# A change to a kernel

A Trainium2 kernel in raw Bass. Each change is traced through the code before it is run; then its result is given, and at the end why.

## The inputs

From the reference program:

~~~python
kernel_name = 'mk_seq_postln_d1_jaxref_r8_6379e1'
_drawn_inputs = setup_inputs
def setup_inputs(seed: int=0):
    np.random.seed(seed)
    _w = jnp.asarray
    def _L0_attn_setup():
        import jax, jax.numpy as jnp
        import numpy as np
        B, S, D_MODEL = (4, 256, 128)
        NUM_HEADS, HEAD_DIM = (16, 64)
        EPS = 1e-06
        key = jax.random.key(seed)
        ks = jax.random.split(key, 6)
        hd = NUM_HEADS * HEAD_DIM
        scale_in = 1.0 / np.sqrt(D_MODEL)
        scale_hd = 1.0 / np.sqrt(hd)
        return {'x': jax.random.normal(ks[0], (B, S, D_MODEL), dtype=jnp.float32), 'w_q': jax.random.normal(ks[1], (D_MODEL, hd), dtype=jnp.float32) * scale_in, 'w_k': jax.random.normal(ks[2], (D_MODEL, hd), dtype=jnp.float32) * scale_in, 'w_v': jax.random.normal(ks[3], (D_MODEL, hd), dtype=jnp.float32) * scale_in, 'w_proj': jax.random.normal(ks[4], (hd, D_MODEL), dtype=jnp.float32) * scale_hd, 'b_proj': jax.random.normal(ks[5], (D_MODEL,), dtype=jnp.float32) * 0.01, 'ln_gamma': jnp.ones((D_MODEL,), dtype=jnp.float32), 'ln_beta': jnp.zeros((D_MODEL,), dtype=jnp.float32)}
    _L0_attn_in = _L0_attn_setup()
    def _L0_ffn_setup():
        import jax, jax.numpy as jnp
        import numpy as np
        DIM = 128
        HIDDEN = 384
        SCALE = 1.0 / 127.0
        def _dequant(w_int, dtype):
            return w_int.astype(dtype) * jnp.asarray(SCALE, dtype)
        key = jax.random.key(seed)
        k_x, k_g, k_u, k_d = jax.random.split(key, 4)
        x = jax.random.normal(k_x, (4, 256, DIM), dtype=jnp.float32)
        w_gate = jax.random.randint(k_g, (HIDDEN, DIM), -127, 128, dtype=jnp.int32)
        w_up = jax.random.randint(k_u, (HIDDEN, DIM), -127, 128, dtype=jnp.int32)
        w_down = jax.random.randint(k_d, (DIM, HIDDEN), -127, 128, dtype=jnp.int32)
        return {'x': x, 'w_gate': w_gate, 'w_up': w_up, 'w_down': w_down}
    _L0_ffn_in = _L0_ffn_setup()
    _d = {'L0_attn_x': _L0_attn_in['x'], 'L0_attn_w_q': _L0_attn_in['w_q'], 'L0_attn_w_k': _L0_attn_in['w_k'], 'L0_attn_w_v': _L0_attn_in['w_v'], 'L0_attn_w_proj': _L0_attn_in['w_proj'], 'L0_attn_b_proj': _L0_attn_in['b_proj'], 'L0_attn_ln_gamma': _L0_attn_in['ln_gamma'], 'L0_attn_ln_beta': _L0_attn_in['ln_beta'], 'L0_ffn_w_gate': _L0_ffn_in['w_gate'], 'L0_ffn_w_up': _L0_ffn_in['w_up'], 'L0_ffn_w_down': _L0_ffn_in['w_down']}
    _x0 = _d['L0_attn_x']
    _d['L0_attn_x'] = jax.random.normal(jax.random.fold_in(jax.random.key(seed), 1), (4, 1024, 128), dtype=_x0.dtype)
    del _x0
    return _d
def setup_inputs(seed=0):
    import zlib
    import numpy as np
    out = dict(_drawn_inputs(seed))
    spreads = {'L0_attn_ln_gamma': (1.0, 0.2), 'L0_attn_ln_beta': (0.0, 0.1)}
    factors = {'L0_attn_b_proj': 6.191}
    for name, (base, spread) in spreads.items():
        noise = np.random.default_rng([zlib.crc32(name.encode()), seed]).standard_normal(out[name].shape)
        drawn = base * np.exp(spread * noise) if base else spread * noise
        out[name] = jnp.asarray(drawn.astype(out[name].dtype))
    for name, factor in factors.items():
        out[name] = (out[name] * factor).astype(out[name].dtype)
    return out
~~~

## The kernel

This version passes the check below. Parts that the changes do not touch are left out, as marked.

~~~python
from contextlib import ExitStack
import concourse.bass as bass
from concourse import mybir
F32 = mybir.dt.float32
F16 = mybir.dt.float16
I32 = mybir.dt.int32
ALU = mybir.AluOpType
# ... lines 8 to 13 stand in the diff
    HD = w_q.shape[1]
    HIDDEN = w_gate.shape[0]
    DH = 64
    T = B * S
    TILES = T // 128
    KT = S // 128
    PB = HD // 128
    PAIRS = B * PB
    HB = HIDDEN // 128
    GROUP = 512
    GT = GROUP // 128
    GROUPS = T // GROUP
    STEPS = 2 * KT
    RING = KT
    ADDS = KT - 1
    W_SCALE = 64.0
    Q_SCALE = DH ** -0.5 / W_SCALE
    MAXJ = 2 * KT
    HALF = KT
    assert D == 128 and S == 1024 and DH * 2 == 128 and PB == 8
    with ExitStack() as ctx:
        def sb(name, shape, dt):
            return ctx.enter_context(nc.sbuf_tensor(name, shape, dt))
        def sem(name):
            return ctx.enter_context(nc.semaphore(name))
        x_tok = sb("x_tok", [128, T], F32)
        y_tok = sb("y_tok", [128, T], F32)
        x_split = sb("x_split", [128, B, 2, S], F16)
        w_split = sb("w_split", [128, PB, 6, 128], F16)
        sil_space = sb("sil_space", [128, GROUP], F32)
        wp_slot = [sb(f"wp_slot{s}", [128, D], F32) for s in range(2)]
        q_hi = [sb(f"q_hi{s}", [128, S], F16) for s in range(2)]
        q_lo = [sb(f"q_lo{s}", [128, S], F16) for s in range(2)]
# ... lines 47 to 52 stand in the diff
        sum_split = sb("sum_split", [128, 2, 2, 2, GROUP], F16)
        o_raw = [sb(f"o_raw{s}", [128, S], F32) for s in range(2)]
        o_norm = sb("o_norm", [128, S], F32)
        row_sum = sb("row_sum", [128, GROUP], F32)
        row_inv = sb("row_inv", [128, S], F32)
        sum_t = sb("sum_t", [128, 2, S // 128], F32)
        inv_t = sb("inv_t", [128, 2, S // 128], F32)
        inv_dram = nc.dram_tensor("inv_dram", [2, S], F32)
        tile_max = [sb(f"tile_max{c}", [128, KT, 2], F32) for c in range(2)]
        max16 = sb("max16", [128, 64], F16)
        max_rows = [sb(f"max_rows{c}", [KT, 128], F16) for c in range(2)]
        ident = sb("ident", [128, 128], F32)
        neg_ident = sb("neg_ident", [128, 128], F16)
        ones = sb("ones", [128, 128], F16)
        b_all = sb("b_all", [128, D], F32)
        gamma_all = sb("gamma_all", [128, D], F32)
        beta_all = sb("beta_all", [128, D], F32)
        wg_split = sb("wg_split", [128, 2, HB, 128], F16)
        wu_split = sb("wu_split", [128, 2, HB, 128], F16)
        wd_t = sb("wd_t", [128, HB, 128], F32)
        stage = probs[:, :, :, :].rearrange("p r h n -> p (r h n)")
# ... lines 74 to 78 left out
        sil = [sil_a[:, 0:GROUP], sil_a[:, GROUP:2 * GROUP], sil_space[:, :]]
        h_all = w_split[:, :, :, :].rearrange("p j k n -> p (j k n)").bitcast(F32)
        h_buf = [h_all[:, s * HB * GROUP:(s + 1) * HB * GROUP] for s in range(2)]
        x1_hi = [a[0][:, 0:GROUP] for a in (k_hi, m_tile)]
        x1_lo = [a[0][:, GROUP:2 * GROUP] for a in (k_hi, m_tile)]
        spare = x_split[:, :, :, :].rearrange("p b l n -> p (b l n)").bitcast(F32)
        r2_buf, out_buf = ([spare[:, (2 * k + s) * GROUP:(2 * k + s + 1) * GROUP] for s in range(2)] for k in range(2))
# ... lines 86 to 93 left out
        ps = ctx.enter_context(nc.psum_tensor("ps", [128, 4096], F32))
        bank = [ps[:, k * 512:(k + 1) * 512] for k in range(8)]
        ring_ps = [ps[:, s * S:(s + 1) * S] for s in range(2)]
# ... lines 97 to 106 left out
        gate_ps = bank[0:2 * HB:2]
        up_ps = bank[1:2 * HB:2]
# ... lines 109 to 115 left out
        padded = sem("padded")
# ... lines 117 to 137 left out
        m_here = [sem(f"m_here{s}") for s in range(2)]
# ... lines 139 to 146 left out
        max_scores = sem("max_scores")
        row_max = sem("row_max")
# ... lines 149 to 151 left out
        scores = sem("scores")
# ... lines 153 to 184 left out
        h_ready = sem("h_ready")
# ... lines 186 to 194 left out
        RING_USERS = ["K", "Q", "V", "S0", "S1", "S2", "S3", "S4", "S5", "S6", "S7", "SPREAD", "S8", "S9", "S10", "S11",
                      "S12", "S13", "S14", "S15"]
        def ring_of(user):
            return ring_ps[RING_USERS.index(user) % 2]
        def ring_before(user, absent):
            at = RING_USERS.index(user) - 2
            while at >= 0 and RING_USERS[at] in absent:
                at -= 2
            return RING_USERS[at] if at >= 0 else None
        def couple_of(m):
            return couple_ps[(m + m // HALF) % 2]
# ... lines 206 to 216 left out
        def adds_to(step):
            return step // KT * ADDS + max(step % KT, 1)
        block = ctx.enter_context(nc.Block())
        class Pair:
# ... lines 221 to 228 left out
            def second(self, n, more=0):
                if isinstance(self.i, int):
                    return (2 * self.i + self.off) // 2 * n + more
                key = ("half", n)
                if key not in self.kept:
                    self.kept[key] = self.eng.snap(self.i * n)
                return self.kept[key] + (self.off // 2 * n + more)
# ... lines 236 to 243 left out
            def batch_cols(self):
                if isinstance(self.i, int):
                    b = (2 * self.i + self.off) // PB
                    return slice(b * S, (b + 1) * S)
                return bass.ds(self.eng.snap((self.i + self.off // 2) // (PB // 2) * S), S)
            def cols(self):
                if isinstance(self.i, int):
                    g = 2 * self.i + self.off
                    return slice(g * GROUP, (g + 1) * GROUP)
                return bass.ds(self.times(GROUP), GROUP)
# ... lines 254 to 263 left out
            def parity(self):
# ... lines 265 to 274 left out
        def _(sp):
            for s in range(2):
                sp.sem_inc(out_free[s], 16)
            def load_x(b):
                sp.dma_start(x_tok[:, b * S:(b + 1) * S].rearrange("p (t d) -> p t d", d=D), x_t[b])\
                  .then_inc(x_loaded[b], 16)
            load_x(0)
            sp.dma_start(w0_stage[:, 2, :], w_v[:, 0:128]).then_inc(w0v_loaded, 16)
            for k, w in ((1, w_k), (0, w_q), (2, w_v)):
                sp.dma_start(w_stage[k], w).then_inc(qkv_loaded[k], 16)
            for k, w in enumerate((w_gate, w_up)):
                sp.dma_start(ffn_int[k].rearrange("p (j d) -> p j d", d=D), w.rearrange("(j p) d -> p j d", p=128))\
                  .then_inc(ffn_loaded, 16)
            sp.dma_start(ffn_int[2], w_down).then_inc(ffn_loaded, 16)
            for vec, all_ in ((b_proj, b_all), (ln_gamma, gamma_all), (ln_beta, beta_all)):
                sp.dma_start(all_[:, :], vec.rearrange("(a n) -> a n", a=1).to_broadcast([128, D]))\
# ... lines 291 to 293 left out
            def fetch_wp(m):
                if m >= 2:
                    sp.wait_ge(projected, m - 1)
                sp.dma_start(wp_slot[m % 2][:, :], w_proj[m % PB * 128:(m % PB + 1) * 128, :])\
                  .then_inc(wp_here[m % 2], 16)
            def fetch_sums(q):
                sp.wait_ge(sum_kept, q + 1)
                if q:
                    sp.wait_ge(inverted, q)
                for c in range(2):
                    for h in range(2):
                        row = SUM_ROWS[c][h].start
                        sp.dma_start(sum_t[ROWS[c], h, :], row_sum[row:row + 1, :].rearrange("a (p t) -> a p t", p=64))\
                          .then_inc(sum_t_here, 16)
            def spread_inverse(q):
                sp.wait_ge(inverted, q + 1)
                if q:
                    sp.wait_ge(inv_here, 32 * q)
                sp.dma_start(inv_dram.rearrange("h (p t) -> p h t", p=128), inv_t[:, :, :]).then_inc(inv_in_dram, 16)
                sp.wait_ge(inv_in_dram, 16 * (q + 1))
                if q:
                    sp.wait_ge(o_normed, q)
                for h in range(2):
                    sp.dma_start(row_inv[ROWS[h], :], inv_dram[h:h + 1, :].to_broadcast([64, S]))\
                      .then_inc(inv_here, 16)
# ... lines 319 to 331 stand in the diff
                if p >= 1:
                    fetch_wp(p - 1)
                place_max(p, 1)
                if p >= 1:
                    fetch_sums(p - 1)
                    spread_inverse(p - 1)
                if n <= LAST:
                    place_max(n, 0)
            fetch_wp(LAST)
            fetch_sums(LAST)
            spread_inverse(LAST)
            for g in range(GROUPS - 1):
                sp.wait_ge(out_ready, g + 1)
                sp.dma_start(out_g[g], split_tiles(out_buf[g % 2])).then_inc(out_free[g % 2], 16)
            for half, ready in ((1, last_ready), (0, out_ready)):
                tiles = slice(half * GT // 2, (half + 1) * GT // 2)
                sp.wait_ge(ready, GROUPS if half == 0 else 1)
                sp.dma_start(out_g[GROUPS - 1][:, tiles, :], split_tiles(out_buf[1])[:, tiles, :]).then_inc(out_free[1], 16)
            sp.wait_ge(out_free[0], 16 + 16 * (GROUPS // 2))
            sp.wait_ge(out_free[1], 32 + 16 * (GROUPS // 2))
        @block.gpsimd
        def _(pool):
# ... lines 354 to 358 left out
            pool.memset(ones[:, :], 1.0).then_inc(consts, 1)
# ... lines 360 to 369 left out
            over = [128, KT, D]
            for b in range(B):
                pool.wait_ge(x_loaded[b], 16)
                pool.tensor_tensor(split_tiles(y_tok[:, b * S:(b + 1) * S]), split_tiles(x_tok[:, b * S:(b + 1) * S]),
# ... lines 374 to 376 left out
            pool.tensor_tensor(split_tiles(x_tok[:, 0:S]), split_tiles(x_tok[:, 0:S]),
                               beta_all[:, :].unsqueeze(1).to_broadcast(over), ALU.add).then_inc(y_begun, 1)
            def pair(p, behind, last):
                batch, step = prepare_step(p)
                for c in range(2):
                    for kt in range(1, KT):
                        done = c * ADDS + kt
                        heads = slice(0, 1 if last and done > SHARED else 2)
                        tot = prob_sum[p.parity][:, c, heads, :]
                        pool.wait_ge(exped, p.times(STEPS, c * KT + kt + 1))
                        if kt == 1 and behind == 2:
                            pool.wait_ge(sum_low, p.times(2, -2))
                        if kt == 1:
# ... lines 390 to 393 left out
                        pool.tensor_tensor(tot, a, probs[:, kt, heads, :], ALU.add).then_inc(summed, 1)
                        if done == 2 and step in (1, 5):
                            rstd_of(2 * batch, 2, step // 5)
            def rstd_of(g, count, k):
                both = slice(g % 2, g % 2 + count)
# ... lines 399 to 411 left out
            def add_x(g):
                cols = slice(g * GROUP, (g + 1) * GROUP)
# ... lines 414 to 436 left out
        def _(act):
# ... lines 438 to 442 left out
                act.wait_ge(w_scaled, at + 1)
                act.activation(w_split[:, 1:, 2 * k, :], w_stage[k].rearrange("p (j n) -> p j n", n=128)[:, 1:, :],
                               ACT.Copy).then_inc(w_high, 1)
            def split_x(b):
                act.wait_ge(x_turned, b + 1)
                act.activation(x_split[:, b, 0, :], x_ps[b], ACT.Copy).then_inc(x_high, 1)
            def keep_q(n, src):
                act.wait_ge(q_proj, n.times(1, 1))
                act.activation(q_hi[n.parity][:, :], src, ACT.Copy, scale=Q_SCALE).then_inc(q_high, 1)
            def keep_k(n, src, first=False):
                act.wait_ge(k_proj, n.times(1, 1))
                if not first:
                    act.wait_ge(scores, n.times(STEPS, -STEPS))
                act.activation(k_hi[n.parity][:, :], src, ACT.Copy, scale=1 / W_SCALE).then_inc(k_high, 1)
            def keep_v(n, src, first=False):
                act.wait_ge(v_proj, n.times(1, 1))
                if not first:
                    act.wait_ge(weighed, n.times(STEPS, -STEPS))
                act.activation(v_slot[n.parity][:, :, :], src.rearrange("p (t n) -> p t n", n=128), ACT.Copy,
                               scale=1 / W_SCALE).then_inc(v_kept, 1)
            def keep_max_rows(n, c):
# ... lines 464 to 470 stand in the diff
                old = step - RING
                if old >= 0:
                    act.wait_ge(weighed, p.times(STEPS, old + 1))
                    act.wait_ge(summed, p.times(2 * ADDS, adds_to(old)))
                    if last:
                        act.wait_ge(summed_late, adds_to(old))
                elif not first:
                    act.wait_ge(weighed, p.times(STEPS, old + 1))
                    act.wait_ge(summed, p.times(2 * ADDS, adds_to(old + STEPS) - 2 * ADDS))
                act.activation(probs[:, step % KT, :, :], ring_of(f"S{step}").rearrange("p (h n) -> p h n", h=2),
                               ACT.Exp).then_inc(exped, 1)
            def keep_o(q, c, first):
                act.wait_ge(weighed, q.times(STEPS, (c + 1) * KT))
                if not first and c == 0:
                    act.wait_ge(o_normed, q.times(1, -1))
                act.activation(o_raw[q.parity][:, c * GROUP:(c + 1) * GROUP], o_ps[c], ACT.Copy).then_inc(o_kept, 1)
            def split_sum(q, c, last=False):
                act.wait_ge(summed, q.times(2 * ADDS, (c + 1) * ADDS))
                if last:
                    act.wait_ge(summed_late, (c + 1) * ADDS)
                if not q.begin:
                    act.wait_ge(sum_spread, q.times(1))
                act.activation(sum_split[:, 0, c, :, :], prob_sum[q.parity][:, c, :, :], ACT.Copy).then_inc(sum_high, 1)
            def keep_sum(q, src, first):
# ... lines 495 to 497 left out
                act.activation(row_sum[:, :], src[:, 0:GROUP], ACT.Copy).then_inc(sum_kept, 1)
# ... lines 499 to 501 left out
            for c in range(2):
                half = slice(c * GROUP, (c + 1) * GROUP)
# ... lines 504 to 507 left out
            low, high = slice(0, GROUP), slice(GROUP, 2 * GROUP)
# ... lines 509 to 526 left out
            def pair(p, behind, last):
                n, q = p.step(1), p.step(-1)
                first = behind == 0
                batch, prepared = prepare_step(p)
                if not last:
                    keep_k(n, ring_of("K"), first)
                    if first:
                        keep_max_rows(start, 0)
                    keep_q(n, ring_of("Q"))
# ... lines 536 to 538 left out
                    if not first:
                        keep_v(n, ring_of("V"))
                if last:
                    turn_kept(0)
                for step in range(STEPS):
                    exp(p, step, first, last)
                    if step == 7 and behind:
# ... lines 546 to 550 left out
                    if step == STEPS - 1 and not last:
# ... lines 552 to 558 left out
                    if step == SPREAD_AT:
                        keep_o(p, 0, behind < 2)
                    if step == SPREAD_AT and first:
                        keep_v(n, ring_of("SPREAD"), True)
                    if step == SPREAD_AT and behind:
                        keep_sum(q, ring_of("SPREAD"), behind == 1)
                    if step == SPREAD_AT and last:
                        turn_kept(1)
                if not last:
                    keep_max_rows(n, 0)
                if last:
# ... lines 570 to 572 left out
            def apply(g, k, tiles=GT):
                cols = slice(g * GROUP, (g + 1) * GROUP)
                dst = split_tiles(out_buf[g % 2] if k == 2 else y_tok[:, cols])
# ... lines 576 to 581 left out
                for t in range(tiles):
                    end = act.activation(dst[:, t, :], src[:, t, :], ACT.Identity, bias=shift[k][:, g % 2, t:t + 1],
# ... lines 584 to 588 left out
            def silu(g, j):
                act.wait_ge(gated, g * HB + j + 1)
                if g:
                    act.wait_ge(h_ready, (g - 1) * HB + j + 1)
# ... lines 593 to 613 left out
        def _(pe):
            pe.wait_ge(made, 4)
            def turn_x(b):
                pe.wait_ge(x_loaded[b], 16)
                for t in range(KT):
                    cols = slice((b * KT + t) * D, (b * KT + t + 1) * D)
                    mm = pe.transpose(x_ps[b][:, t * 128:(t + 1) * 128], x_tok[:, cols], ident[:, :])
                mm.then_inc(x_turned, 1)
            def turn_ffn(k):
                for j in range(HB):
                    mm = pe.transpose(ffn_ps[k][:, j * 128:(j + 1) * 128], ffn_f[k][:, j * 128:(j + 1) * 128],
                                      ident[:, :])
                mm.then_inc(ffn_turned, 1)
            def project(w, x_hl, k, dst, done):
                for t in range(3):
                    project_pass(w, x_hl, k, dst, t, done)
            def project_pass(w, x_hl, k, dst, t, done):
                wp, xp = ((2 * k, 1), (2 * k + 1, 0), (2 * k, 0))[t]
                for c in range(2):
                    mm = pe.matmul(dst[:, c * 512:(c + 1) * 512], w[:, wp, :], x_hl[:, xp, c * 512:(c + 1) * 512],
                                   start=t == 0, stop=t == 2)
                if t == 2:
                    mm.then_inc(done, 1)
            def project_values(w, x_hl, dst):
                for t in range(KT):
                    for i, (wp, xp) in enumerate(((4, 1), (5, 0), (4, 0))):
                        mm = pe.matmul(dst[:, t * 128:(t + 1) * 128], x_hl[:, xp, t * 128:(t + 1) * 128],
                                       w[:, wp, :], start=i == 0, stop=i == 2)
                mm.then_inc(v_proj, 1)
            def ring_free(p, user, absent):
                n, q, r = p.step(1), p.step(-1), p.step(-2)
                before = ring_before(user, absent)
                if before is None:
                    if not p.begin:
                        pe.wait_ge(exped, p.times(STEPS, RING_USERS.index(user) % 2 - 1))
                elif before == "K":
                    pe.wait_ge(k_low, n.times(1, 1))
                elif before == "V":
                    pe.wait_ge(v_kept, n.times(1, 1))
                elif before == "SPREAD" and p.begin:
                    pe.wait_ge(v_kept, 2)
                elif before == "SPREAD":
                    pe.wait_ge(sum_kept, q.times(1, 1))
                elif before == "Q":
                    pe.wait_ge(q_low, n.times(1, 1))
                else:
                    pe.wait_ge(exped, p.times(STEPS, int(before[1:]) + 1))
            def max_tiles(n, m):
                qt, half = m // 2, m % 2
                if m == 0:
                    pe.wait_ge(q_high, n.times(1, 1))
                    pe.wait_ge(k_high, n.times(1, 1))
                    pe.wait_ge(row_max, n.times(MAXJ))
                    if 2 <= n.number <= B:
                        pe.wait_ge(x_low, n.number - 1)
                if m == 1:
                    pe.wait_ge(o_kept, n.times(2, -1))
                    pe.wait_ge(m_rows, n.times(2))
                if m == HALF:
                    pe.wait_ge(row_max, n.times(MAXJ, HALF))
                    if n.number == LAST:
                        pe.wait_ge(x1_low, 1)
                    if n.number == 0:
                        pe.wait_ge(v_kept, 1)
                        pe.wait_ge(ffn_kept, 3)
                if m == HALF + 1:
                    pe.wait_ge(m_rows, n.times(2, 1))
                    if n.number == 0:
                        pe.wait_ge(ffn_low, 2)
                    if n.number >= 1:
                        pe.wait_ge(o_kept, n.times(2))
                    if n.number >= 2:
                        pe.wait_ge(y_added, n.times(1, -1))
                if m % HALF >= 2:
                    pe.wait_ge(row_max, n.times(MAXJ, m - 1))
                for h in range(2):
                    mm = pe.matmul(couple_of(m)[:, h * 512:(h + 1) * 512], q_hi[n.parity][ROWS[h], qt * 128:(qt + 1) * 128],
                                   k_hi[n.parity][ROWS[h], half * 512:(half + 1) * 512], start=True, stop=True)
                mm.then_inc(max_scores, 1)
            def turn_max(n, c):
                pe.wait_ge(m_joined, n.times(2, c + 1))
                pe.matmul(turned_ps[c][0:64, 0:128], max16[:, :], neg_ident[:, :], start=True, stop=True)\
                  .then_inc(m_turned, 1)
            def score(p, step, absent):
# ... lines 698 to 717 stand in the diff
                if kt == 0 and c == 0:
                    pe.wait_ge(v_kept, p.times(1, 1))
                if kt == 0 and c == 0:
                    pe.wait_ge(row_max, p.times(MAXJ, MAXJ - 1))
                if kt == 0 and c == 1:
                    pe.wait_ge(row_max, p.times(MAXJ, MAXJ if last else MAXJ + HALF - 1))
                for h in range(2):
                    mm = pe.matmul(o_ps[c][ROWS[h], :], v_slot[p.parity][:, kt, ROWS[h]], probs[:, kt, h, :],
                                   start=kt == 0, stop=kt == KT - 1)
                mm.then_inc(weighed, 1)
            def spread_sum(q, dst):
                pe.wait_ge(sum_high, q.times(2, 2))
                pe.wait_ge(sum_low, q.times(2, 2))
                for part in (1, 0):
                    for c in range(2):
                        for h in range(2):
                            mm = pe.matmul(dst[SUM_ROWS[c][h], 0:GROUP], ones[:, 0:32], sum_split[:, part, c, h, :],
                                           start=part == 1, stop=part == 0)
                mm.then_inc(sum_spread, 1)
            def project_o(q, dst):
                pe.wait_ge(o_normed, q.times(1, 1))
                pe.wait_ge(wp_here[q.parity], q.second(16, 16))
                for t in range(KT):
                    mm = pe.matmul(dst[:, t * D:(t + 1) * D], o_norm[:, t * 128:(t + 1) * 128],
                                   wp_slot[q.parity][:, :], start=True, stop=True)
                mm.then_inc(projected, 1)
            start = Pair(pe, 0, 0)
            pe.wait_ge(x_loaded[0], 16)
            for t in range(KT):
                mm = pe.transpose(x_ps[0][:, t * 128:(t + 1) * 128], x_tok[:, t * D:(t + 1) * D], ident[:, :])
                if t == KT // 2 - 1:
                    mm.then_inc(x0_turned, 1)
            mm.then_inc(x_turned, 1)
            w0, x0 = w_split[:, 0, :, :], x_split[:, 0, :, :]
            def first_project(k, dst, c, done):
                half = slice(c * 512, (c + 1) * 512)
                for t, (wp, xp) in enumerate(((2 * k, 0), (2 * k + 1, 0), (2 * k, 1))):
# ... lines 755 to 761 left out
                    mm = pe.matmul(dst[:, half], w0[:, wp, :], x0[:, xp, half], start=t == 0, stop=t == 2)
                mm.then_inc(done, 1)
            def first_couple(m):
                qt, half = m % (HALF // 2), m // (HALF // 2)
                if m >= 2:
                    pe.wait_ge(row_max, m - 1)
                for h in range(2):
                    mm = pe.matmul(couple_of(m)[:, h * 512:(h + 1) * 512], q_hi[0][ROWS[h], qt * 128:(qt + 1) * 128],
                                   k_hi[0][ROWS[h], half * 512:(half + 1) * 512], start=True, stop=True)
                mm.then_inc(max_scores, 1)
# ... lines 772 to 775 left out
            for m in range(HALF):
                if m == 0:
                    pe.wait_ge(head_kept, 2)
                if m == HALF // 2:
# ... lines 780 to 783 left out
                if m == 4:
                    pe.wait_ge(w_high, 1)
                    pe.wait_ge(w_low, 1)
                    pe.wait_ge(k_low, 1)
                if 4 <= m <= 6:
                    project_pass(w1, x0, 1, ring_of("K"), m - 4, k_proj)
                if m == 6:
                    pe.wait_ge(w_high, 2)
                    pe.wait_ge(w_low, 2)
                    pe.wait_ge(q_low, 1)
                    project_pass(w1, x0, 0, ring_of("Q"), 0, q_proj)
            project_pass(w1, x0, 0, ring_of("Q"), 1, q_proj)
            turn_max(start, 0)
            project_pass(w1, x0, 0, ring_of("Q"), 2, q_proj)
            pe.wait_ge(row_max, HALF)
            pe.wait_ge(w0_low, 2)
            project_values(w0, x0, head_v)
            pe.wait_ge(ffn_cast, 3)
            turn_ffn(0)
            pe.wait_ge(m_rows, 1)
            turn_ffn(1)
# ... lines 805 to 811 stand in the diff
                absent = ("K", "Q", "V") if last else () if behind else ("V",)
                if not last:
                    w_n, x_n = w_split[:, n.number % PB, :, :], x_split[:, n.number // PB, :, :]
                if not last and behind:
                    if n.number >= PB:
                        pe.wait_ge(x_high, n.number // PB)
                        pe.wait_ge(x_low, n.number // PB)
                    ring_free(p, "K", absent)
                    project(w_n, x_n, 1, ring_of("K"), k_proj)
                    ring_free(p, "Q", absent)
# ... lines 822 to 838 stand in the diff
                        if old in TURN_BEFORE and not (last and old >= KT):
                            turn_max((p, n)[old // KT], TURN_BEFORE[old])
                            if old < KT and 1 <= p.number < B:
                                turn_x(p.number)
                        weigh(p, old, behind == 0, last)
                    if step == SPREAD_AT and last:
                        turn(1)
                    if step == SPREAD_AT and not behind:
                        pe.wait_ge(w_high, 3)
                        pe.wait_ge(w_low, 3)
                        ring_free(p, "SPREAD", absent)
                        project_values(w_n, x_n, ring_of("SPREAD"))
                    if step == SPREAD_AT and behind:
                        ring_free(p, "SPREAD", absent)
                        spread_sum(q, ring_of("SPREAD"))
            end = Pair(pe, 0, LAST)
            def turn(g):
                pe.wait_ge(x1_ready, g + 1)
                if g:
                    pe.wait_ge(x1_low, g)
                else:
# ... lines 860 to 862 left out
                for t in range(GT):
                    tile = (g * GT + t) * D
                    mm = pe.transpose(turn_ps[:, t * 128:(t + 1) * 128], y_tok[:, tile:tile + D], ident[:, :])
                mm.then_inc(x1_turned, 1)
            def gate_up(g, j):
                if j == 0:
                    pe.wait_ge(x1_high, g + 1)
                    pe.wait_ge(x1_low, g + 1)
                if g:
                    pe.wait_ge(h_ready, (g - 1) * HB + j + 1)
                for w_t, dst in ((wg_split, gate_ps), (wu_split, up_ps)):
                    if g == 0 and j == 2 and dst is up_ps:
                        pe.wait_ge(sum_kept, PAIRS)
                    for t, (wp, x1) in enumerate(((0, x1_hi), (1, x1_hi), (0, x1_lo))):
                        mm = pe.matmul(dst[j], w_t[:, wp, j, :], x1[g % 2], start=t == 0, stop=t == 2)
                mm.then_inc(gated, 1)
            def down(g):
                pe.wait_ge(h_ready, (g + 1) * HB)
                if g:
                    pe.wait_ge(r2_ready, g)
                for t in range(GT):
                    for j in range(HB):
                        mm = pe.matmul(down_ps[:, t * D:(t + 1) * D],
                                       h_buf[g % 2][:, j * GROUP + t * 128:j * GROUP + (t + 1) * 128],
                                       wd_t[:, j, :], start=j == 0, stop=j == HB - 1)
# ... lines 888 to 895 stand in the diff
                            mm.then_inc(downed, 1)
            def groups():
                gate_up(0, 0)
                gate_up(0, 1)
                project_o(end.step(-1), beside)
                spread_sum(end, last_spread)
                pe.wait_ge(o_kept, 2 * PAIRS)
                gate_up(0, 2)
                for g in range(1, GROUPS):
                    gate_up(g, 0)
                    if g == 1:
                        pe.wait_ge(y_added, LAST)
                    if g + 1 < GROUPS:
                        turn(g + 1)
                    down(g - 1)
                    if g == 2:
                        project_o(end, late)
                    gate_up(g, 1)
                    if g == 2:
                        pe.wait_ge(y_added, PAIRS)
                    gate_up(g, 2)
                last_down(GROUPS - 1)
            over_pairs(pe, pair, lambda p: pair(p, 2, True))
            groups()
        @block.vector
# ... lines 921 to 926 stand in the diff
                dve.tensor_tensor(x_split[:, b, 1, :], x_ps[b], x_split[:, b, 0, :], ALU.subtract).then_inc(x_low, 1)
            def part_q(n, src):
                dve.wait_ge(q_high, n.times(1, 1))
                dve.scalar_tensor_tensor(out=q_lo[n.parity][:, :], in0=src, scalar=Q_SCALE, in1=q_hi[n.parity][:, :],
                                         op0=ALU.mult, op1=ALU.subtract).then_inc(q_low, 1)
            def part_k(n, src):
                dve.wait_ge(k_high, n.times(1, 1))
                dve.scalar_tensor_tensor(out=k_lo[n.parity][:, :], in0=src, scalar=1 / W_SCALE,
                                         in1=k_hi[n.parity][:, :], op0=ALU.mult, op1=ALU.subtract).then_inc(k_low, 1)
            def first_max(m):
                dve.wait_ge(max_scores, m + 1)
                dve.tensor_reduce(tile_max[0][:, m % (HALF // 2)::KT // 2, m // (HALF // 2)],
                                  couple_of(m).rearrange("p (h n) -> p h n", h=2), AX_X, ALU.max).then_inc(row_max, 1)
            def max_tiles(n, m):
                at = m % HALF
                dve.wait_ge(max_scores, n.times(MAXJ, m + 1))
                dve.tensor_reduce(tile_max[m // HALF][:, at // 2::KT // 2, at % 2],
                                  couple_of(m).rearrange("p (h n) -> p h n", h=2), AX_X, ALU.max).then_inc(row_max, 1)
# ... lines 945 to 951 stand in the diff
            def invert(q, first=False):
                dve.wait_ge(sum_t_here, q.times(64, 64))
                if not first:
                    dve.wait_ge(inv_in_dram, q.times(16))
                dve.reciprocal(inv_t[:, :, :], sum_t[:, :, :]).then_inc(inverted, 1)
            def split_sum(q, c):
                dve.wait_ge(sum_high, q.times(2, c + 1))
                dve.tensor_tensor(sum_split[:, 1, c, :, :], prob_sum[q.parity][:, c, :, :], sum_split[:, 0, c, :, :],
                                  ALU.subtract).then_inc(sum_low, 1)
            def norm_o(r, first=False):
                dve.wait_ge(inv_here, r.times(32, 32))
                dve.wait_ge(o_kept, r.times(2, 2))
                if not first:
                    dve.wait_ge(projected, r.times(1))
                dve.tensor_tensor(o_norm[:, :], o_raw[r.parity][:, :], row_inv[:, :], ALU.mult).then_inc(o_normed, 1)
            def add_y(q, src):
                dve.wait_ge(projected, q.times(1, 1))
                y = y_tok[:, q.batch_cols()]
                dve.tensor_tensor(y, src, y, ALU.add).then_inc(y_added, 1)
            start = Pair(dve, 0, 0)
            dve.wait_ge(w0_high, 1)
            dve.scalar_tensor_tensor(out=w_split[:, 0, 1:5:2, :], in0=w0_stage[:, 0:2, :], scalar=W_SCALE,
                                     in1=w_split[:, 0, 0:4:2, :], op0=ALU.mult, op1=ALU.subtract).then_inc(w0_low, 1)
            for c in range(2):
                half = slice(c * GROUP, (c + 1) * GROUP)
# ... lines 977 to 982 left out
            for m in range(HALF):
# ... lines 984 to 995 left out
            def base_x(b):
                tiles = split_tiles(x_tok[:, b * S:(b + 1) * S])
                dve.tensor_tensor(tiles, tiles, beta_all[:, :].unsqueeze(1).to_broadcast([128, KT, D]), ALU.add)\
                   .then_inc(x_based, 1)
            def pair(p, behind, last):
                n, q, r = p.step(1), p.step(-1), p.step(-2)
                batch, prepared = prepare_step(p)
                part_k(n, ring_of("K"))
                part_q(n, ring_of("Q"))
                if not behind:
# ... lines 1006 to 1008 left out
                if behind == 2:
                    add_y(r, late)
                for m in range(MAXJ):
                    max_tiles(p if m < HALF else n, (m + HALF) % MAXJ)
                    if m == 7:
                        join_max(p, 1)
                    if m == 7 and behind:
# ... lines 1016 to 1030 left out
                    if m == 11 and behind:
                        invert(q, behind == 1)
                join_max(n, 0)
                split_sum(p, 0)
                if behind:
                    norm_o(q, behind == 1)
            def last_pair(p):
# ... lines 1038 to 1040 left out
                for m in range(HALF, MAXJ):
                    max_tiles(p, m)
# ... lines 1043 to 1045 left out
                for c in range(2):
                    tot = prob_sum[p.parity][:, c, 1:2, :]
                    for kt in range(1, KT):
                        done = c * ADDS + kt
# ... lines 1050 to 1053 left out
                        dve.wait_ge(exped, p.times(STEPS, c * KT + kt + 1))
                        if kt == 1:
# ... lines 1056 to 1060 left out
                        dve.tensor_tensor(tot, a, probs[:, kt, 1:2, :], ALU.add).then_inc(summed_late, 1)
# ... lines 1062 to 1068 left out
            def stats_of(g, k):
                tiles = split_tiles(r2_buf[g % 2] if k == 2 else y_tok[:, g * GROUP:(g + 1) * GROUP])
# ... lines 1071 to 1084 left out
            def scale_gamma(b):
                tiles = split_tiles(y_tok[:, b * S:(b + 1) * S])
                dve.wait_ge(t_ready, 2 * b + 2)
                dve.tensor_tensor(tiles, tiles, gamma_all[:, :].unsqueeze(1).to_broadcast([128, KT, D]), ALU.mult)\
                   .then_inc(gamma_done, 2)
            def add_x(b):
                cols = slice(b * S, (b + 1) * S)
# ... lines 1092 to 1097 left out
            def hidden(g, j):
                dve.wait_ge(silu_done, g * HB + j + 1)
                if g >= 2:
                    dve.wait_ge(downed, g - 1)
                cols = slice(j * GROUP, (j + 1) * GROUP)
                dve.scalar_tensor_tensor(out=h_buf[g % 2][:, cols], in0=up_ps[j], scalar=1 / W_SCALE, in1=sil[j],
                                         op0=ALU.mult, op1=ALU.mult).then_inc(h_ready, 1)
            def add_x1(g):
# ... lines 1106 to 1108 left out
                dve.tensor_tensor(r2_buf[g % 2], down_ps, y_tok[:, g * GROUP:(g + 1) * GROUP], ALU.add)\
                   .then_inc(r2_ready, 1)
            def last_out(g):
                s, two = g % 2, GT // 2
                dve.wait_ge(out_ready, g - 1)
                for half in range(2):
                    tiles = slice(half * two, (half + 1) * two)
                    cols = slice(g * GROUP + half * two * D, g * GROUP + (half + 1) * two * D)
# ... lines 1117 to 1180 left out
~~~

## The check

Each version is built for the chip and then run in the instruction-level simulator with its race detector on. The run must end, and the outputs must be finite and agree with the reference within bounds. A version can fail by a data race, a semaphore race, a deadlock, NaN or inf, wrong values, a read of memory that it has not written, or a refusal by the build. The simulator fills memory that was never written with NaN and refuses most reads of bytes that still belong to an earlier tile. The race detector takes semaphore waits and drains, with what follows from them, as order. Queue order serves between TensorE's matmuls and transposes, except in the row-tile case below; on another engine it does not order a compute instruction's write after an earlier compute instruction's read, whatever the distance. It also counts as data races, when nothing orders them, two engines on one PSUM bank and 32-partition quadrant, reads included; two matmuls from different row tiles of one tiling mode into one bank and quadrant; and two Pool instructions in which different Q7 cores both read or both write the same 16 partitions, the cores being counted from each operand's start partition. A wait on an engine's compute instruction covers its earlier compute instructions. Most reads of SBUF or PSUM bytes last written under another tensor's name are refused, padding included.

## Change 1, to the kernel above

~~~diff
--- before.py
+++ after.py
@@ -8,6 +8,7 @@
 ACT = mybir.ActivationFunctionType
 AX_X = mybir.AxisListType.X
 ROWS = (slice(0, 64), slice(64, 128))
+MAX_ROWS = ((slice(0, 32), slice(64, 96)), (slice(32, 64), slice(96, 128)))
 SUM_ROWS = ((slice(0, 32), slice(32, 64)), (slice(64, 96), slice(96, 128)))
 def attention_ffn_program(nc, x, w_q, w_k, w_v, w_proj, b_proj, ln_gamma, ln_beta, w_gate, w_up, w_down, out):
     B, S, D = x.shape
@@ -47,6 +48,7 @@
         k_hi = [sb(f"k_hi{s}", [128, S], F16) for s in range(2)]
         k_lo = [sb(f"k_lo{s}", [128, S], F16) for s in range(2)]
         m_tile = [sb(f"m_tile{s}", [128, S], F16) for s in range(2)]
+        m_side = [sb(f"m_side{s}", [128, GROUP], F16) for s in range(2)]
         v_slot = [sb(f"v_slot{s}", [128, KT, 128], F32) for s in range(2)]
         probs = sb("probs", [128, RING, 2, GROUP], F32)
         prob_sum = [sb(f"prob_sum{s}", [128, 2, 2, GROUP], F32) for s in range(2)]
@@ -319,13 +321,16 @@
             def place_max(n, c):
                 sp.wait_ge(m_rows, 2 * n + c + 1)
                 if n < 2:
-                    sp.wait_ge(padded, 3)
+                    sp.wait_ge(padded, 5)
                 else:
                     sp.wait_ge(scores, STEPS * (n - 1))
                 for h in range(2):
                     sp.dma_start(m_tile[n % 2][64 * h:64 * h + 1, c * GROUP:(c + 1) * GROUP]
                                  .rearrange("a (t n) -> a t n", n=128),
                                  max_rows[c][KT // 2 * h:KT // 2 * (h + 1), :]).then_inc(m_here[n % 2], 16)
+                    if c == 0:
+                        sp.dma_start(m_side[n % 2][64 * h + 32:64 * h + 33, :].rearrange("a (t n) -> a t n", n=128),
+                                     max_rows[0][KT // 2 * h:KT // 2 * (h + 1), :]).then_inc(m_here[n % 2], 16)
             place_max(0, 0)
             for p in range(PAIRS):
                 n = p + 1
@@ -464,7 +469,7 @@
                 act.wait_ge(m_turned, 2 * n.number + c + 1)
                 if n.number:
                     before = n.number - 1
-                    act.wait_ge(m_here[before % 2], before // 2 * 64 + 32 * (c + 1))
+                    act.wait_ge(m_here[before % 2], before // 2 * 96 + 64 + 32 * c)
                 act.activation(max_rows[c][:, :], turned_ps[c][0:KT, 0:128], ACT.Copy).then_inc(m_rows, 1)
             def exp(p, step, first, last):
                 act.wait_ge(scores, p.times(STEPS, step + 1))
@@ -698,20 +703,36 @@
                 s, c, kt = p.parity, step // KT, step % KT
                 dst = ring_of(f"S{step}")
                 keys, queries = slice(kt * 128, (kt + 1) * 128), slice(c * 512, (c + 1) * 512)
-                ring_free(p, f"S{step}", absent)
+                if step >= 2:
+                    ring_free(p, f"S{step}", absent)
                 if step == 0:
                     pe.wait_ge(q_low, p.times(1, 1))
                     pe.wait_ge(k_low, p.times(1, 1))
+                begun = step < 2
                 for t, (k, q) in enumerate(((k_hi, q_hi), (k_lo, q_hi), (k_hi, q_lo))):
                     for h in range(2):
-                        pe.matmul(dst[:, h * 512:(h + 1) * 512], k[s][ROWS[h], keys], q[s][ROWS[h], queries],
-                                  start=t == 0, stop=False)
-                if kt == 0:
-                    pe.wait_ge(m_here[s], p.second(64, 32 * (c + 1)))
+                        mm = pe.matmul(dst[:, h * 512:(h + 1) * 512], k[s][ROWS[h], keys], q[s][ROWS[h], queries],
+                                       start=t == 0 and not begun, stop=begun and t == 2)
+                if begun:
+                    mm.then_inc(scores, 1)
+                    return
+                if step == KT:
+                    pe.wait_ge(m_here[s], p.second(96, 96))
                 for h in range(2):
                     mm = pe.matmul(dst[:, h * 512:(h + 1) * 512], ones[ROWS[h], :], m_tile[s][ROWS[h], queries],
                                    start=False, stop=True)
                 mm.then_inc(scores, 1)
+            def begin_scores(p, absent):
+                s = p.parity
+                ring_free(p, "S0", absent)
+                ring_free(p, "S1", absent)
+                pe.wait_ge(m_here[s], p.second(96, 64))
+                for step, m in ((0, m_tile), (1, m_side)):
+                    dst = ring_of(f"S{step}")
+                    for h in range(2):
+                        rows = MAX_ROWS[step][h]
+                        pe.matmul(dst[:, h * 512:(h + 1) * 512], ones[rows, :], m[s][rows, 0:GROUP],
+                                  start=True, stop=False)
             def weigh(p, step, first, last):
                 c, kt = step // KT, step % KT
                 pe.wait_ge(exped, p.times(STEPS, step + 1))
@@ -805,7 +826,7 @@
             pe.wait_ge(v_kept, 1)
             turn_ffn(2)
             pe.wait_ge(w_low, 3)
-            pe.wait_ge(padded, 3)
+            pe.wait_ge(padded, 5)
             pe.wait_ge(consts, 1)
             def pair(p, behind, last):
                 n, q, r = p.step(1), p.step(-1), p.step(-2)
@@ -822,17 +843,19 @@
                     project(w_n, x_n, 0, ring_of("Q"), q_proj)
                 if last:
                     turn(0)
+                if not last and behind:
+                    ring_free(p, "V", absent)
+                    project_values(w_n, x_n, ring_of("V"))
                 if behind == 2:
                     pe.wait_ge(o_kept, p.times(2))
                     pe.wait_ge(m_rows, p.times(2, 1))
                     project_o(r, late)
-                if not last and behind:
-                    ring_free(p, "V", absent)
-                    project_values(w_n, x_n, ring_of("V"))
+                max_tiles(p, HALF)
+                begin_scores(p, absent)
                 for step in range(STEPS):
-                    if step < KT:
+                    if 1 <= step < KT:
                         max_tiles(p, HALF + step)
-                    elif not last:
+                    elif step >= KT and not last:
                         max_tiles(n, step - KT)
                     score(p, step, absent)
                     for old in VISITS.get(step, ()):
@@ -888,8 +911,10 @@
                 mm.then_inc(downed, 1)
             def last_down(g):
                 for j in range(HB):
-                    pe.wait_ge(h_ready, g * HB + max(j, 1) + 1)
+                    pe.wait_ge(h_ready, g * HB + j + 1)
                     for t in range(GT):
+                        if j == 0 and t == 2:
+                            pe.wait_ge(h_ready, g * HB + 2)
                         mm = pe.matmul(bank[t][:, 0:D], h_buf[g % 2][:, j * GROUP + t * 128:j * GROUP + (t + 1) * 128],
                                        wd_t[:, j, :], start=j == 0, stop=j == HB - 1)
                         if j == HB - 1 and t % 2:
@@ -921,6 +946,7 @@
         def _(dve):
             for s in range(2):
                 dve.memset(m_tile[s][:, :], 0.0).then_inc(padded, 1)
+                dve.memset(m_side[s][:, :], 0.0).then_inc(padded, 1)
             dve.memset(max16[:, :], 0.0).then_inc(padded, 1)
             def split_x(b):
                 dve.wait_ge(x_high, b)
@@ -945,7 +971,7 @@
             def join_max(n, c, first=False):
                 dve.wait_ge(row_max, n.times(MAXJ, HALF * (c + 1)))
                 if first:
-                    dve.wait_ge(padded, 3)
+                    dve.wait_ge(padded, 5)
                 else:
                     dve.wait_ge(m_turned, n.times(2, c))
                 dve.tensor_reduce(max16[:, 0:KT], tile_max[c][:, :, :], AX_X, ALU.max).then_inc(m_joined, 1)
~~~

### Trace

1. Hunks in order.
- `MAX_ROWS`: new 32-partition slices 0, 64 / 32, 96.
- `m_side`: two `[128, 512]` F16 SBUF tensors.
- `place_max`: `padded` 3→5, and two extra DMAs at c=0 on `m_here`.
- `keep_max_rows`: `m_here` arithmetic goes from 64 to 96 per pair.
- `score`: steps 0 and 1 lose the max matmul and ring wait; the `m_here` wait stays only at step KT.
- `begin_scores`: four new matmuls into the S0 and S1 rings.
- PE start: `padded` 5.
- PE `pair`: V projection moves ahead of `project_o`; `max_tiles(p, HALF)` and `begin_scores` move ahead of the step loop.
- `last_down`: finer `h_ready` waits.
- DVE: two more memsets; `join_max` waits for 5.

2. Space. `m_side` adds 2048 bytes per partition. The printed `sb` shapes sum to about 179072 bytes with it, against roughly 212992 usable. Some declarations may be in omitted lines, but the margin is about 33 KiB.

3. `padded`. DVE now increments for m_tile0, m_side0, m_tile1, m_side1 and max16, which is 5. The printed waits all ask for 5: SP for n < 2, PE before the pairs, and `join_max` when first. Every byte of `m_side` is zeroed before any DMA or matmul touches it.

4. Contents of `m_side`. The DMA writes partition 64h+32, so 32 and 96. The source `max_rows[0][4h:4h+4, :]` holds 4×128 = 512 values and the destination row has 512. `MAX_ROWS[1]` is 32:64 and 96:128, each holding exactly one data row with zeros elsewhere. `MAX_ROWS[0]` is 0:32 and 64:96, holding `m_tile` rows 0 and 64. With `ones[rows, :]` as stationary operand, each product broadcasts head h's row. Steps 0 and 1 both have c = 0, so columns 0:GROUP are the right queries.

5. `m_here` counts. Pair n adds 4×16 = 64 at c=0 and 32 at c=1. For n=0: 64, then 96. For n=2 on the same semaphore: 160, then 192. PE waits for `p.second(96, 64)`: 64 at p=0, 160 at p=2, and 15·96+64 = 1504 at p=31. At step KT it waits for `second(96, 96)`: 96, 192, 1536. ACT waits for `before // 2 * 96 + 64 + 32 * c`, 64 or 96 for before=0. All agree.

6. Could a c=1 DMA fill in for an unfinished c=0 DMA at the value 64? `place_max(p, 1)` needs `m_rows` 2p+2, hence `turn_max(p, 1)` on PE. That call stands inside the step loop, after `begin_scores` has waited for all 64. The c=1 increments are therefore ordered behind that wait. `place_max(p+2, 0)` needs scores 16(p+1), so all of pair p, including its step-KT wait. No mixture is possible.

7. Overwriting. At n ≥ 2, `m_side[n%2]` is rewritten after `scores` reaches 16(n-1), all scores of pair n-2. The begin matmuls precede those scores, and the Trainium skill's "TensorE: Matmul & The Clock Gate" page says matmuls complete in program order. `max_rows[0]` is rewritten only after all four c=0 DMAs are counted.

8. Ring freedom. S0 sits at index 3 (ring 1), S1 at index 4 (ring 0).
- Pair 0: S0 follows Q, `q_low` 2; S1 skips V and follows K, `k_low` 2.
- Middle pair: S0 follows Q, S1 follows V, waiting for `v_kept` n+1.
- Last pair: none before; S0 waits for `exped` 16p (S15), S1 for 16p-1 (S14).

Both rings are free before the new start=True writes. From S2 the original wait is kept, S2 following S0 with `exped` 16p+1.

9. Does the earlier `v_kept` wait close a cycle? ACT runs `keep_v` before its exp loop, needing `v_proj`, which PE has issued, and `weighed` 16p, all of pair p-1. In pair 0 `keep_v` of n is at SPREAD and S1 does not wait for it. Three ACT lines before `keep_v` are not shown.

10. Does `begin_scores` wait on something behind itself? `m_here` 64 for pair p needs SP's `place_max(p, 0)`, which comes after `spread_inverse(p-2)`, fed by DVE's `invert` at m=11 of pair p-1. It also needs ACT's `keep_max_rows(p, 0)` at the end of pair p-1, fed by PE's `turn_max(n, 0)` there. All precede pair p's scores. For p=0, ACT keeps the rows after `keep_k(n)`, whose projection PE has already issued. No cycle appears.

11. The V and `project_o` swap. V waits for `k_low` p+2. DVE does `part_k` and `part_q` before `add_y(r, late)`, so it does not need `projected` first. `project_o` needs `o_normed` r+1, produced at the end of DVE pair p-1. Its own `o_kept` and `m_rows` waits travel with it, and it still precedes `max_tiles(p, HALF)` and the `y_added` wait at HALF+1.

12. PE row tiles. The four begin matmuls use row tiles 0, 64, 32, 96 and write four different banks, so they do not meet one another. The later score matmuls use 64-row tiles 0 and 64 on the same banks. Is that a conflict for S1, 32:64 against 0:64? The stated rule concerns different row tiles of one tiling mode; these are 32-row and 64-row modes, and the array rows overlap. The skill's tiling text lists start partitions 0/32/64/96 as legal, so 96 is allowed.

13. Accumulation. start=True covers each bank's 128 partitions and 512 columns. Steps 0 and 1 have `start` False because of `not begun`, and stop at t=2. Between begin and S1, PE issues `max_tiles` HALF and HALF+1 in `couple_ps`; that placement is not printed, but the passing order already wrote couples while ring data was unread. VISITS is not printed, so a visit at step 0 cannot be excluded, though weighing writes `o_ps`. `scores` rises once per step, 16 per pair.

14. `max_tiles` coverage: m=8 before the loop, 9..15 at steps 1..7, then `n` tiles 0..7. Count and order are as before.

15. `last_down`. At j=0, t=0 and 1 write banks 0 and 1, gate and up of j=0, both consumed once `h_ready` is g·3+1. t=2 and 3 write banks 2 and 3, gate and up of j=1, behind g·3+2. `h_buf` block 0 is ready at the first wait. j=1 and j=2 wait for 2 and 3.

16. No fault is found. The riskiest access is the S1 begin matmul, issued early into ring 0 from row tile 32; `ring_free(p, "S1", absent)` closes the ring hazard, `pe.wait_ge(m_here[s], p.second(96, 64))` the operand. Remaining doubt lies in mixed row-tile modes in one bank and in unseen lines. The forecast is that it passes.

Verdict before the run: it passes the check (chance of passing: 82 in 100).

### Result

The version passed the check.

## Why change 1 passed

A near version failed with a data race:

~~~text
PsumBankConflict: PSUM bank conflict (core 0): DVE READ(ps) and the earlier PE WRITE(ps) both use PSUM bank 6, partitions 0-31, and nothing orders them: the earlier instruction is PE instruction #89 and engine DVE is only synchronized with PE instructions through #84.
Prior Instruction I-5729 :  PE Matmult out=[dt.float32@ps_set+3072:[[4096, 128], [1, 512]]] in=[dt.float16@k_hi1_set:[[1024, 64], [1, 512]], dt.float16@q_hi1_set+512:[[1024, 64], [1, 128]]] start_tensor_calc=True stop_tensor_calc=True tile_size=(64, 128) tile_position=(0, 0) 
[cut]
~~~

From that version to this one:

~~~diff
--- before.py
+++ after.py
@@ -856,5 +856,5 @@
                     if 1 <= step < KT:
                         max_tiles(p, HALF + step)
-                    elif not last:
+                    elif step >= KT and not last:
                         max_tiles(n, step - KT)
                     score(p, step, absent)
@@ -914,4 +914,6 @@
                     pe.wait_ge(h_ready, g * HB + j + 1)
                     for t in range(GT):
+                        if j == 0 and t == 2:
+                            pe.wait_ge(h_ready, g * HB + 2)
                         mm = pe.matmul(bank[t][:, 0:D], h_buf[g % 2][:, j * GROUP + t * 128:j * GROUP + (t + 1) * 128],
                                        wd_t[:, j, :], start=j == 0, stop=j == HB - 1)
~~~

The riskiest point is step 0 of the PE step loop. Because `max_tiles(p, HALF)` now stands before the loop, the first branch is `if 1 <= step < KT`. `elif step >= KT and not last` then makes step 0 issue no couple.

The near version had `elif not last`, so step 0 ran `max_tiles(n, -8)`. For m = -8, qt is -4 and half is 0, giving q columns -512:-384 of 1024, which are 512:640, and k columns 0:512. The message prints exactly `q_hi1_set+512` with 128 columns and `k_hi1_set` with 512. None of the branches m == 0, 1, HALF, HALF + 1 or `m % HALF >= 2` applies, so no wait precedes the matmul.

`couple_of(-8)` is index (-8-1) % 2 = 1, and `couple_of(8)` is 9 % 2 = 1. The stray matmul therefore rewrites the couple at `ps_set+3072`, bank 6, that tile HALF filled. The DVE read is likely the `tensor_reduce` of tile HALF; the message cuts that instruction off. The stray `max_scores` increment would also shift later counts.

The deciding rule, from the check and the PSUM page, is that two engines may not be unordered on one bank and quadrant.

The second differing line, `pe.wait_ge(h_ready, g * HB + 2)`, guards banks 2 and 3 in `last_down`; its absence was not run alone.

The trace in hindsight. The forecast was right. Step 14 decided it by counting m = 8 before the loop, 9 to 15 at steps 1 to 7, then n's tiles 0 to 7, so step 0 issues none. It did not quote the `elif`. Step 15 closes the near version's other difference.

Step 13 is false in "Between begin and S1, PE issues `max_tiles` HALF and HALF+1": HALF is issued before `begin_scores`, so only HALF+1 lies between.

Steps 9 and 13 touch left-out lines (ACT lines before `keep_v`, VISITS, the couple banks); the message now places couple 1 from bank 6. The pass settles step 12's doubt about mixed 32-row and 64-row tiles for the checker only, not for the chip.

To carry over. When the first iteration of a loop body is moved ahead of the loop and its `if` range narrowed, check which `elif` or `else` now catches the excluded index, and evaluate the helper with the resulting negative argument: slices, bank choice and which waits still fire.
